# A change to a kernel

A Trainium2 kernel in raw Bass. Each change is traced through the code before it is run; then its result is given, and at the end why.

## The inputs

The reference program's inputs, by name, type and shape:

~~~text
L0_attn_a_x: float32 [1, 2048, 128]
L0_attn_a_Wq: float32 [128, 128]
L0_attn_a_Wk: float32 [128, 128]
L0_attn_a_Wv: float32 [128, 128]
L0_attn_b_Wq: float32 [128, 128]
L0_attn_b_bq: float32 [128]
L0_attn_b_Wk: float32 [128, 128]
L0_attn_b_bk: float32 [128]
L0_attn_b_Wv: float32 [128, 128]
L0_attn_b_bv: float32 [128]
L0_attn_b_Wp: float32 [128, 128]
L0_attn_b_bp: float32 [128]
L0_ffn_Wr: float32 [128, 8]
L0_ffn_br: float32 [8]
L0_ffn_W1: float32 [8, 128, 512]
L0_ffn_b1: float32 [8, 512]
L0_ffn_W2: float32 [8, 512, 128]
L0_ffn_b2: float32 [8, 128]
L1_attn_a_in_proj_w: float32 [512, 128]
L1_attn_a_conv_w: float32 [256, 1, 4]
L1_attn_a_conv_b: float32 [256]
L1_attn_a_x_proj_w: float32 [64, 256]
L1_attn_a_dt_proj_w: float32 [256, 64]
L1_attn_a_dt_proj_b: float32 [256]
L1_attn_a_A_log: float32 [256]
L1_attn_a_D: float32 [256]
L1_attn_a_out_proj_w: float32 [128, 256]
L1_attn_b_W_DQ: float32 [128, 32]
L1_attn_b_b_DQ: float32 [32]
L1_attn_b_W_UQ: float32 [32, 1024]
L1_attn_b_b_UQ: float32 [1024]
L1_attn_b_W_DKV: float32 [128, 32]
L1_attn_b_b_DKV: float32 [32]
L1_attn_b_W_UK: float32 [32, 1024]
L1_attn_b_b_UK: float32 [1024]
L1_attn_b_W_UV: float32 [32, 1024]
L1_attn_b_b_UV: float32 [1024]
L1_attn_b_W_QR: float32 [32, 256]
L1_attn_b_b_QR: float32 [256]
L1_attn_b_W_KR: float32 [128, 32]
L1_attn_b_b_KR: float32 [32]
L1_attn_b_W_O: float32 [1024, 128]
L1_attn_b_b_O: float32 [128]
L1_ffn_kernel: float32 [128, 128]
L1_ffn_bias: float32 [128]
L1_ffn_a: float32 [128, 16]
L1_ffn_b: float32 [16, 128]
L2_attn_a_W_in: float32 [128, 512]
L2_attn_a_conv_w: float32 [256, 1, 3]
L2_attn_a_conv_b: float32 [256]
L2_attn_a_W_B: float32 [256, 16]
L2_attn_a_W_C: float32 [256, 16]
L2_attn_a_A: float32 [16]
L2_attn_a_D: float32 [256]
L2_attn_a_W_out: float32 [256, 128]
L2_attn_b_wq: float32 [16, 128, 8]
L2_attn_b_bq: float32 [16, 1, 8]
L2_attn_b_wk: float32 [16, 128, 8]
L2_attn_b_bk: float32 [16, 1, 8]
L2_attn_b_wv: float32 [16, 128, 8]
L2_attn_b_bv: float32 [16, 1, 8]
L2_attn_b_wo: float32 [128, 128]
L2_attn_b_bo: float32 [128]
L2_ffn_wi: float32 [512, 128]
L2_ffn_bi: float32 [512]
L2_ffn_wo: float32 [128, 512]
L2_ffn_bo: float32 [128]
L2_ffn_lora_A: float32 [8, 16, 128]
L2_ffn_lora_B: float32 [8, 512, 16]
L2_ffn_gate_w: float32 [8, 128]
L2_ffn_gate_b: float32 [8]
L3_attn_a_Wq: float32 [128, 128]
L3_attn_a_Wk: float32 [128, 128]
L3_attn_a_Wv: float32 [128, 128]
L3_attn_a_Wkl: float32 [128, 128]
L3_attn_a_Wvl: float32 [128, 128]
L3_attn_a_haar_Wk: float32 [4, 8, 8]
L3_attn_a_haar_Wv: float32 [4, 8, 8]
L3_attn_a_haar_scale: float32 [4]
L3_attn_a_Wg: float32 [128, 256]
L3_attn_a_bg: float32 [128]
L3_attn_a_Wgo: float32 [1, 128]
L3_attn_a_bgo: float32 [1]
L3_attn_a_Wo: float32 [128, 128]
L3_attn_a_bo: float32 [128]
L3_attn_b_w_qkv: float32 [128, 384]
L3_attn_b_w_out: float32 [128, 128]
L3_attn_b_b_out: float32 [128]
L3_attn_b_mask_logits: float32 [5]
L3_ffn_gate_w: float32 [128, 8]
L3_ffn_gate_b: float32 [8]
L3_ffn_w1: float32 [8, 128, 512]
L3_ffn_b1: float32 [8, 512]
L3_ffn_w2: float32 [8, 512, 128]
L3_ffn_b2: float32 [8, 128]
~~~

## The kernel

This version passes the check below. Parts that the changes do not touch are left out, as marked.

~~~python
from contextlib import ExitStack
import numpy as np
import concourse.bass as bass
from concourse import mybir
F32 = mybir.dt.float32
BF16 = mybir.dt.bfloat16
ACT = mybir.ActivationFunctionType
ALU = mybir.AluOpType
AX = mybir.AxisListType
P = 128
T = 2048
D = 128
NT = T // P
CW = 512
NC = T // CW
TPC = CW // P
# ... lines 17 to 39 left out
    def sb(self, name, shape, dt=F32):
        return self.stack.enter_context(self.nc.sbuf_tensor(f"{self.name}_{name}", shape, dt))
# ... lines 42 to 47 left out
    def __init__(self, rows, rest, jobs, Vt, Wv, bv=None, turned=None, task=None):
        self.rows, self.rest, self.jobs, self.turned, self.Vt, self.Wv, self.bv, self.task = rows, rest, jobs, turned, Vt, Wv, bv, task
def residual_and_norm(g, pairs=None, bias=None, routed=False, first=False, jobs=(), jobs_ready=None, tables_in=None, heads=None, router=None, tokens=None):
# ... lines 51 to 53 left out
    with Stage(g, "norm") as st:
# ... lines 55 to 61 left out
        XB = 2 if tokens is None else NC
# ... lines 63 to 108 left out
        def first_part(act, n):
            if heads.turned is not None:
                act.wait_ge(turned, n + 1)
                act.activation(part(0, n), of(heads.rest, n), ACT.Identity).then_inc(first_done, 1)
# ... lines 113 to 116 left out
        def less_first(dve, n):
            dve.wait_ge(first_done, n + 1)
            rest = of(heads.rest, n)
            if heads.turned is not None:
                dve.tensor_tensor(rest, rest, part(0, n), ALU.subtract).then_inc(first_less, 1)
# ... lines 122 to 128 left out
        def second_part(act, n):
            act.wait_ge(on_dve if heads.turned is None else first_less, n + 1)
            act.activation(part(1, n), of(heads.rest, n), ACT.Identity).then_inc(second_done, 1)
        def less_second(dve, n):
            dve.wait_ge(second_done, n + 1)
            rest = of(heads.rest, n)
            dve.tensor_tensor(rest, rest, part(1, n), ALU.subtract).then_inc(second_less, 1)
# ... lines 136 to 139 left out
        with nc.Block() as block:
# ... lines 141 to 300 left out
            def _(pool):
# ... lines 302 to 312 left out
                def turn(n):
                    pool.wait_ge(on_dve, 2 * n + 2)
                    pool.tensor_tensor(of(heads.rest, n), of(heads.rest, n), of(heads.turned, n), ALU.add).then_inc(turned, 1)
                def third_part(n):
                    pool.wait_ge(second_less, n + 1)
                    pool.tensor_copy(part(2, n), of(heads.rest, n)).then_inc(third_done, 1)
# ... lines 319 to 495 left out
E_N = 8
# ... lines 497 to 499 left out
def split3(ch, dve, parts, value, rest):
    ch.link(dve.tensor_copy(parts[0], value))
    ch.link(dve.tensor_tensor(rest, value, parts[0], ALU.subtract))
    ch.link(dve.tensor_copy(parts[1], rest))
    ch.link(dve.tensor_tensor(rest, rest, parts[1], ALU.subtract))
    ch.link(dve.tensor_copy(parts[2], rest))
# ... lines 506 to 526 left out
    rows = 19
# ... lines 528 to 577 left out
    at = result_rows(n)
# ... lines 579 to 584 left out
def routed_experts(g, probability, name, b2):
    nc, W, v, X = g.nc, g.W, g.logits, g.X
    tokens, results = g.scratch["tokens"], g.scratch["results"]
    S, PICKS = SLOT_TILES, 2 * NT
    QUARTERS, PARTS = 4, 3
    PQ = PICKS // QUARTERS
    WB, XB, YB, AHEAD = 3, 10, 12, 8
# ... lines 592 to 595 left out
    with Stage(g, "routed") as st:
# ... lines 597 to 608 left out
        both = st.sb("both", [P, E_N, NT], BF16)
        upto, first = st.sb("upto", [P, E_N, NT]), st.sb("first", [P, E_N, NT])
# ... lines 611 to 616 left out
        place = st.sb("place", [P, 2, PICKS])
# ... lines 618 to 653 left out
        with nc.Block() as block:
# ... lines 655 to 804 left out
            def _(dve):
# ... lines 806 to 827 left out
                dve.tensor_tensor(in_tile[:], W["slot_tiles"].unsqueeze(1).to_broadcast([P, PICKS, S]),
                                  place[:, 0, :].unsqueeze(2).to_broadcast([P, PICKS, S]), ALU.is_equal).then_inc(in_tile_ready, 1)
                for q in range(QUARTERS):
# ... lines 831 to 834 left out
                    dve.tensor_tensor(lane[:, n, :], W["lanes"].unsqueeze(1).to_broadcast([P, PQ, P]),
                                      place[:, 1, n].unsqueeze(2).to_broadcast([P, PQ, P]), ALU.is_equal).then_inc(lane_ready, 1)
# ... lines 837 to 869 left out
                if not probability:
                    dve.wait_ge(gates_made, 2)
                    dve.tensor_reduce(gates[:], gate_table[:, 0:PARTS * S].rearrange("p (a s) -> p s a", s=S), AX.X, ALU.add).then_inc(gates_ready, 1)
# ... lines 873 to 902 left out
SETS = 3
ROW = DH + 1
SCALE = 1.0 / float(np.sqrt(DH))
def exp_steps(causal):
    if causal:
        which = [[(j, c, c) for c in range(NC)] for j in range(4)]
        which += [[(4 + i, 1, 1), (4 + i, 2, 2), (4 + i, 3, 3), (12 + i, 3, 4)] for i in range(4)]
        which += [[(8 + i, 2, 2), (8 + i, 3, 3), (9 + i, 2, 5), (9 + i, 3, 4)] for i in (0, 2)]
    else:
        which = [[(j, c, c) for c in range(NC)] for j in range(NT)]
# ... lines 913 to 915 left out
        for j, c, place in tiles:
# ... lines 917 to 922 left out
def max_units(causal):
# ... lines 924 to 926 left out
    whole = [(8 + n, 0, 1024, False) for n in range(8)]
    pairs = [(whole[4 + n], diagonal[(0, 8, 1, 9)[n]]) for n in range(4)]
    pairs += [(diagonal[low + at], diagonal[9 - low + at]) for low in (2, 3, 4) for at in (0, 8)]
    units = []
    while len(units) < 24:
        if len(units) in SINGLES:
# ... lines 933 to 939 left out
class HeadRows:
# ... lines 941 to 950 left out
        self.FILLED = 16 * sets
# ... lines 952 to 963 left out
    def copy_keys(self, eng, a):
        for i, b in enumerate(self.places[1]):
            if a == b:
                eng.dma_start(self.ks[0][DH * i:DH * (i + 1), :], self.k[a][0:DH, :]).then_inc(self.rows_in[0], 16)
# ... lines 968 to 985 left out
    n, at = 3 - a, (0, 3, 5)[a] * DH
# ... lines 987 to 989 left out
    n, at = 3 - a, (0, 3, 5)[a] * DH
# ... lines 991 to 994 left out
    rows = slice(h * DH, (h + 1) * DH)
# ... lines 996 to 1003 left out
def head_loop(g, Vt, attnT, rows, causal):
    nc = g.nc
    groups, S = exp_steps(causal)
# ... lines 1007 to 1009 left out
    units = max_units(causal)
    U = len(units)
    SB, PS = 3, 12
    AHEAD = 7 if causal else 8
# ... lines 1014 to 1025 left out
    with Stage(g, "heads") as st:
# ... lines 1027 to 1038 left out
        m, mrest = st.sb("m", [P, NT]), st.sb("mrest", [P, NT])
        mparts = st.sb("mparts", [P, 3, NT], BF16)
        mT = [st.sb(f"mT{i}", [3 * NT, P], BF16) for i in range(2)]
        m_in = [st.sem(f"m_in{i}") for i in range(SETS)]
# ... lines 1043 to 1062 left out
        with nc.Block() as block:
# ... lines 1064 to 1077 left out
            def _(sp):
# ... lines 1079 to 1090 left out
                def put_maxima(sp, h):
                    sp.wait_ge(ex_done, turned(h) + 1)
                    sp.dma_start(qs[h % SETS][TWICE:SUM_ROWS, :], mT[h % 2][:]).then_inc(m_in[h % SETS], 16)
# ... lines 1094 to 1099 left out
                sp.wait_ge(rows.filled, rows.FILLED)
# ... lines 1101 to 1123 left out
            def _(pe):
                def max_pass(xs):
# ... lines 1126 to 1140 left out
                    for x in xs:
                        _i, _half, w, diag = units[x % U]
                        if diag:
                            pe.matmul(mps[x % 2][:, w - P:w], g.ident_bf[:], g.mask_q[:], start=False, stop=True).then_inc(mx_ready, 1)
                def turn_max(h):
# ... lines 1146 to 1149 left out
                    pe.transpose(sps[e % SB][:, 0:P // 2].bitcast(BF16)[0:3 * NT, :], mparts[:].rearrange("p a t -> p (a t)"),
                                 g.ident_bf[:]).then_inc(sc_ready, 1)
                def scores(h, n, j, c, off, _place):
                    e = entry(h, n)
                    if n == 0:
                        pe.wait_ge(m_in[h % SETS], m_there(h))
# ... lines 1156 to 1161 left out
                    for low in range(0, P if diag else 0, QUAD):
                        ins = pe.matmul(sps[e % SB][low:low + QUAD, 0:P], g.ident_bf[:, low:low + QUAD], g.mask_k[:], start=False, stop=True,
                                        tile_position=(0, low))
                    ins.then_inc(sc_ready, 1)
                def product(h, s):
# ... lines 1167 to 1174 left out
                    for n, j, c, off, place in groups[s]:
                        row = 32 * (c if place < NC else place - NC)
                        p = pslot[(h * S + n) % PS][:, 0:CW - off]
                        if causal and (s == 0 or place >= NC):
# ... lines 1179 to 1186 left out
                while x < U + FIRST // 2:
# ... lines 1188 to 1190 left out
                while x < U + FIRST:
# ... lines 1192 to 1194 left out
                for h in range(HEADS):
                    for s, group in enumerate(groups):
                        for tile_of in group:
                            n = tile_of[0]
                            scores(h, *tile_of)
                            while x < due(h, n):
                                both = causal and x % U not in SINGLES
# ... lines 1202 to 1207 left out
                        late.append((h * S + group[-1][0], (h, s)))
                for _n, which in late:
                    product(*which)
                pe.wait_ge(inverted, 1)
                pe.wait_ge(spread_in, 16)
                pe.wait_ge(mx_taken, HEADS * U)
# ... lines 1214 to 1217 left out
            def _(act):
                def copy_max(h):
                    e = turned(h)
                    act.wait_ge(sc_ready, e + 1)
                    if h >= 2:
                        act.wait_ge(m_in[(h - 2) % SETS], m_there(h - 2))
                    act.activation(mT[h % 2][:], sps[e % SB][:, 0:P // 2].bitcast(BF16)[0:3 * NT, :], ACT.Identity).then_inc(ex_done, 1)
# ... lines 1225 to 1236 left out
                act.dma_start(qs[0][TWICE:SUM_ROWS, :], mT[0][:]).then_inc(m_in[0], 16)
# ... lines 1238 to 1253 left out
            def _(dve):
                def join_max(h):
                    dve.wait_ge(mx_taken, U * (h + 1))
# ... lines 1257 to 1265 left out
                for x in range(HEADS * U):
                    h, u = divmod(x, U)
                    i, half, w, _d = units[u]
# ... lines 1269 to 1294 left out
        rows = HeadRows(mem.enter_context(Stage(g, "head_rows")), SETS, TWICE, g.minus[0:3, :], True)
# ... lines 1296 to 1301 left out
        head_loop(g, Vt, attnT, rows, causal=False)
# ... lines 1303 to 1307 left out
        rows = HeadRows(mem.enter_context(Stage(g, "head_rows")), SETS, TWICE, g.minus[0:3, :], True)
# ... lines 1309 to 1326 left out
        head_loop(g, Vt, attnT, rows, causal=True)
# ... lines 1328 to 1333 left out
        rows = HeadRows(mem.enter_context(Stage(g, "head_rows")), SETS, TWICE, g.minus[0:3, :], True)
# ... lines 1335 to 1373 left out
        head_loop(g, Vt, attnT, rows, causal=False)
# ... lines 1375 to 1400 left out
        both = st.sb("both", [P, 2, DI])
# ... lines 1402 to 1729 left out
def lora_experts(g):
    nc, nT, yT, W, ready = g.nc, g.nT, g.yT, g.W, g.loaded["L2f"]
    BANKS, UNITS = 4, NC * NF
    with ExitStack() as stages:
# ... lines 1734 to 1737 left out
        st = stages.enter_context(Stage(g, "lora"))
# ... lines 1739 to 1748 left out
        with nc.Block() as block:
            @block.tensor
            def _(pe):
# ... lines 1752 to 1767 left out
                def first(u):
# ... lines 1769 to 1789 left out
                for u in range(UNITS):
# ... lines 1791 to 1794 left out
                    first(u)
# ... lines 1796 to 1807 left out
            def _(act):
# ... lines 1809 to 1811 left out
                def relu(u, which, there, done):
# ... lines 1813 to 1816 left out
                    act.activation(hr[which][u % 2][:], hps[u % BANKS][:], ACT.Relu, bias=W["L2f_bi"][:, f:f + 1]).then_inc(done, 1)
# ... lines 1818 to 1826 left out
            def _(dve):
                out = Chain(dve, o_ready)
                def masked(c, which):
                    dve.wait_ge(e_ready, 2 * c + which + 1)
                    dve.tensor_tensor(am[which][:, chunk(c)], aT[:, chunk(c)], eps[:], ALU.mult).then_inc(am_ready, 1)
# ... lines 1832 to 1851 left out
MLA_H, DC, DK = 8, 32, 128
MLA_SCALE = 1.0 / float(np.sqrt(DK + DC))
KC = 2 * DC
TRIPLE = 3 * DC
def latent_attention(g):
    nc, W, ready, nT = g.nc, g.W, g.loaded["L1b"], g.nT
    with Stage(g, "mla_mem") as mem:
        keys = mem.sb("keys", [P, T])
# ... lines 1860 to 1865 left out
        with Stage(g, "mla_loop_mem") as lm:
# ... lines 1867 to 1870 left out
            q_side = [lm.sb(f"q_side{i}", [P, CW], BF16) for i in range(2)]
            minus = lm.sb("minus", [P, P], BF16)
            residual_and_norm(g, *g.pending, jobs=[Job(keys, [(W["L1b_Wk2"], nT)], W["L1b_bk2"]),
                                                   Job(cq, [(W["L1b_Wq"], nT)], W["L1b_bq"])], jobs_ready=ready)
            with Stage(g, "mla_prep") as st:
                vps = st.ps("vps", [P, NT, DC])
                gps = st.ps("gps", [P, MLA_H, DC + 1])
# ... lines 1878 to 1883 left out
                def copies(rows, source):
                    return [(maps[rows, :, :].rearrange("p h (r a) -> p h r a", r=4), source[:, :, 0:DC].unsqueeze(2).to_broadcast([DC, MLA_H, 4, DC])),
                            (tilt[rows, :], source[:, :, DC])]
                with nc.Block() as block:
                    @block.tensor
                    def _(pe):
                        uq, uk, uv, wo = (W[f"L1b_{n}"].rearrange("p (h j) -> p h j", h=MLA_H) for n in ("UQ1T", "UKT", "UVT", "WO"))
                        for h in range(MLA_H):
                            for low in (0, KC):
                                ins = pe.matmul(gps[low:low + DC, h, :], uk[:, h, :], uq[:, h, :], start=True, stop=True, tile_position=(0, low))
                        ins.then_inc(g_ready, 1)
                        for i in range(NT):
                            ins = pe.matmul(vps[:, i, :], nT[:, tile(i)], W["L1b_Wk"][:, 0:DC], start=True, stop=True)
# ... lines 1897 to 1905 left out
                    def _(pool):
                        pool.memset(minus[:], -1.0).then_inc(cleared, 1)
                        for t in q_side:
                            pool.memset(t[:], 0.0).then_inc(cleared, 1)
                        pool.wait_ge(cleared, 3)
                        for c in range(NC):
                            r = slice(DC * c, DC * (c + 1))
                            pool.tensor_copy(queries[r, :], cq[r, chunk(c)]).then_inc(copied, 1)
                    @block.vector
                    def _(dve):
# ... lines 1916 to 1919 left out
                        dve.memset(Vt[:, :, DC:2 * DC], 1.0)
                        dve.memset(rough_q[TRIPLE:TRIPLE + 3, :], 1.0)
                        dve.wait_ge(g_ready, 1)
                        for low in (0, KC):
                            for out, value in copies(slice(low, low + DC), gps[low:low + DC, :, :]):
# ... lines 1925 to 1930 left out
                        dve.tensor_tensor(Vt[:, :, 0:DC], vps[:], W["L1b_bkv"].unsqueeze(1).to_broadcast([P, NT, DC]), ALU.add)
# ... lines 1932 to 1938 left out
                    def _(act):
                        for low in (DC, KC + DC):
                            for out, value in copies(slice(low, low + DC), rope[low:low + DC]):
# ... lines 1942 to 1951 left out
            latent_head_loop(g, kh, queries, rough_q, q_side, minus, keys, maps, tilt, Vt, pc)
        residual_and_norm(g, [(pc[0], Bm[:, 0, :]), (pc[1], Bm[:, 1, :])], ybias[:])
def latent_head_loop(g, kh, queries, rough_q, q_side, minus, keys, maps, tilt, Vt, pc):
    nc = g.nc
    S = NT * 2
    U = NT * 2
    RING = 3
    SLOTS = 6
# ... lines 1960 to 1965 stand in the diff
    DIRECT = 12
    ADDS = DIRECT - 1
    PARTS = 3 * NT
    LASTH = MLA_H - 1
    K_ROWS = TRIPLE + 3
    with Stage(g, "latent_heads") as st:
        ring = [st.ps(f"ring{i}", [P, 2 * CW]) for i in range(RING)]
        ops = st.ps("ops", [P, CW])
        misc = st.ps("misc", [P, CW])
        tps = misc[:, 0:P // 2].bitcast(BF16)
        tilt_rows = misc[:].bitcast(BF16)
        rough_k = [st.sb(f"rough_k{i}", [P, T], BF16) for i in range(2)]
        tiltT = st.sb("tiltT", [PARTS, MLA_H, P], BF16)
# ... lines 1979 to 1981 left out
        STAGED = 2 * (MLA_H - KEPT)
# ... lines 1983 to 1987 left out
        kh_in = [st.sem(f"kh_in{i}") for i in range(3)]
        tilt_rest = pslot[0][:, 0:P].rearrange("p (h t) -> p h t", h=MLA_H)
        tilt_parts = pslot[1][:].bitcast(BF16)[:, 0:MLA_H * PARTS].rearrange("p (h a t) -> p h a t", h=MLA_H, a=3)
# ... lines 1991 to 1997 stand in the diff
        (k_ready, k_copied, k_rounded, k_rest, sc_ready, ex_done, pv_done, z_done, mx_ready, mx_taken, m_split,
         m_turned, m_copied, o_copied, o_out, dve_done, dve_cleared) = (st.sem(n) for n in (
             "k_ready", "k_copied", "k_rounded", "k_rest", "sc_ready", "ex_done", "pv_done", "z_done",
             "mx_ready", "mx_taken", "m_split", "m_turned", "m_copied", "o_copied", "o_out", "dve_done", "dve_cleared"))
        tilt_ready, tilt_split_done, tilt_split, tilt_turned, tilt_scaled, tilt_copied = (st.sem(n) for n in (
            "tilt_ready", "tilt_split_done", "tilt_split", "tilt_turned", "tilt_scaled", "tilt_copied"))
# ... lines 2004 to 2006 left out
        def rows_of(h):
            return pc[h // 4][DC * (h % 4):DC * (h % 4 + 1), :]
        def slot(p, h):
            return pslot[(S * h + p) % SLOTS]
        def sums_done(h):
            return (added_last, 0) if h == LASTH else (added, ADDS * h)
        def taken(eng, p, h):
            if p // 2 < DIRECT:
# ... lines 2015 to 2035 stand in the diff
            return ring[home[place[which]]]
        def bank(which, x):
            return pair_of(which)[:, x * CW:(x + 1) * CW]
        freed = {place["score", h, p]: (ex_done, S * h + p + 1) for h in range(MLA_H) for p in range(S)}
        freed.update({place["max", h, u]: (mx_taken, U * h + u + 1) for h in range(MLA_H) for u in range(U)})
        freed.update({place["keys", h, x]: (k_rest, 2 * h + x + 1) for h in range(KEPT) for x in range(2)})
# ... lines 2042 to 2049 stand in the diff
            done, base = sums_done(h)
            eng.wait_ge(ex_done, S * h + 2 * j + x + 1)
            if j > 1:
                eng.wait_ge(done[x], base + j - 1)
            so_far = slot(x, h)[:] if j == 1 else psum[h % 2][:, x, :]
            eng.tensor_tensor(psum[h % 2][:, x, :], so_far, slot(2 * j + x, h)[:], ALU.add).then_inc(done[x], 1)
        with nc.Block() as block:
            @block.sync
            def _(sp):
                def store(sp, h):
                    sp.wait_ge(o_divided, h + 1)
                    for c in range(NC if h + 1 < MLA_H else 2):
# ... lines 2062 to 2074 stand in the diff
                    h, at = KEPT + i // 2, half_of(i % 2)
                    sp.wait_ge(staged_made, 2 * i + 2)
                    sp.dma_start(g.scratch["latent_keys"][h][:, at], staged[i % 4][0:DC, :]).then_inc(staged_out[i % 4], 16)
                    sp.wait_ge(staged_rest, i + 1)
                    sp.dma_start(g.scratch["latent_rough"][h][:, at], staged_rough[i % 4][0:TRIPLE, :]).then_inc(staged_rough_out[i % 4], 16)
# ... lines 2080 to 2088 stand in the diff
                        for i in range(4):
                            sp.wait_ge(staged_rough_out[i], 16 * STAGED // 4)
                    if h + 2 < MLA_H:
                        sp.wait_ge(sc_ready, 2 * S * h + 1)
# ... lines 2093 to 2100 left out
            def _(pool):
                for i in range(STAGED):
                    low = staged_rough[i % 4][DC:KC, :]
                    pool.wait_ge(staged_made, 2 * i + 2)
                    pool.tensor_tensor(low, staged[i % 4][DC:KC, :], low, ALU.subtract).then_inc(staged_rest, 1)
                for i in range(4):
                    pool.wait_ge(staged_rough_out[i], 16 * STAGED // 4)
                for h in range(LASTH):
# ... lines 2109 to 2114 left out
            def _(pe):
                def make_keys(h, pair):
                    wait_for_banks(pe, ("keys", h, pair))
                    for x in range(2):
                        half = slice(KC * x, KC * (x + 1))
                        pe.matmul(bank(("keys", h, pair), x), maps[half, h, :], keys[half, chunk(2 * pair + x)], start=True, stop=True).then_inc(k_ready, 1)
                def max_pair(h, u):
                    i, pair = u % NT, u // NT
                    if i == 0:
                        if h < KEPT:
                            pe.wait_ge(k_rest, 2 * h + pair + 1)
# ... lines 2126 to 2128 left out
                    for x in range(2):
                        ins = pe.matmul(bank(("max", h, u), x), rough_q[0:K_ROWS, tile(i)], rough_k[h % 2][0:K_ROWS, chunk(2 * pair + x)],
                                        start=True, stop=True)
                    ins.then_inc(mx_ready, 1)
                def turn_max(h):
# ... lines 2134 to 2143 stand in the diff
                            pe.wait_ge(kh_in[h % 3], 16 * NC * (h // 3 + (0 if h % 3 < KEPT else 1)))
                    wait_for_banks(pe, ("score", h, p))
                    for x in range(2):
                        c = 2 * (p % 2) + x
                        r = slice(DC * c, DC * (c + 1))
                        pe.matmul(bank(("score", h, p), x), kh[h % 3][r, tile(p // 2)], queries[r, :], start=True, stop=False,
                                  tile_position=(DC * c, 0))
                    for x in range(2):
                        c = 2 * (p % 2) + x
                        r = slice(DC * c, DC * (c + 1))
                        pe.matmul(bank(("score", h, p), x), minus[r, :], q_side[h % 2][r, :], start=False, stop=True,
                                  tile_position=(DC * c, 0)).then_inc(sc_ready, 1)
                def product(h, j):
# ... lines 2157 to 2165 left out
                    if j >= DIRECT:
                        for c in range(NC):
                            pe.matmul(misc[DC * c:DC * (c + 1), :], Vt[:, 0, DC:2 * DC], at[c], start=(j == DIRECT), stop=False,
                                      tile_position=(0, DC * c))
                    for c in range(NC):
                        ins = pe.matmul(ops[DC * c:DC * (c + 1), :], Vt[:, j, 0:DC], at[c], start=(j == 0), stop=(j == NT - 1),
                                        tile_position=(0, DC * c))
                    ins.then_inc(pv_done, 1)
                def denominators(h):
                    done, base = sums_done(h)
                    for x in range(2):
                        pe.wait_ge(done[x], base + ADDS)
                    for c in range(NC):
                        ins = pe.matmul(misc[DC * c:DC * (c + 1), :], Vt[:, 0, DC:2 * DC],
# ... lines 2180 to 2193 stand in the diff
                for pair in range(2):
                    make_keys(1, pair)
                for u in range(2, U):
# ... lines 2197 to 2207 stand in the diff
                    for p in range(S):
                        scores(h, p)
                        if p % 2:
                            for unit in maxima_at(h, p - 1):
# ... lines 2212 to 2219 left out
                            denominators(h - 1)
                        if h + 1 < MLA_H and p == TURNED:
                            turn_max(h + 1)
                product(LASTH, NT - 1)
# ... lines 2224 to 2233 stand in the diff
                    act.wait_ge(k_ready, 2 * (2 * KEPT + i + 1))
                    if i == 0:
                        act.wait_ge(tilt_split, 1)
                    if i >= 4:
                        act.wait_ge(staged_rough_out[i % 4], 16 * (i // 4))
                    act.activation(staged_rough[i % 4][0:TRIPLE, :], source[0:TRIPLE, :], ACT.Identity).then_inc(staged_made, 1)
                    if i >= 4:
                        act.wait_ge(staged_out[i % 4], 16 * (i // 4))
                    act.activation(staged[i % 4][0:KC, :], source[0:KC, :], ACT.Identity).then_inc(staged_made, 1)
# ... lines 2243 to 2262 stand in the diff
                act.wait_ge(tilt_scaled, 1)
                for h in range(MLA_H):
                    for p in range(S):
                        n = S * h + p
# ... lines 2267 to 2281 left out
                take_product(LASTH)
                act.wait_ge(o_divided, MLA_H)
                for c in range(2, NC):
                    act.dma_start(rows_of(LASTH)[:, chunk(c)], osb[DC * c:DC * (c + 1), :]).then_inc(o_late, 16)
                act.wait_ge(o_late, 32)
            @block.vector
            def _(dve):
                LINKS = 6
                def split_tilt():
                    dve.wait_ge(tilt_ready, 1)
                    value = ops[:, 0:MLA_H * NT].rearrange("p (t h) -> p h t", h=MLA_H)
                    ch = Chain(dve, tilt_split_done)
                    split3(ch, dve, [tilt_parts[:, :, a, :] for a in range(3)], value, tilt_rest)
                    dve.nop().then_inc(tilt_split, 1)
# ... lines 2296 to 2302 stand in the diff
                    dve.tensor_reduce(mx[:, u % NT, u // NT:u // NT + 1], pair_of(("max", h, u))[:], AX.X, ALU.max).then_inc(mx_taken, 1)
                def split_max(h):
# ... lines 2305 to 2311 stand in the diff
                    at = misc[:, piece * CW // 4:(piece + 1) * CW // 4]
                    dve.reciprocal(at, at).then_inc(o_inverted, 1)
                def divide(h):
                    dve.wait_ge(o_inverted, 4 * (h + 1))
                    dve.wait_ge(o_copied, h + 1)
                    dve.tensor_tensor(osb[:], misc[:], osb[:], ALU.mult).then_inc(o_divided, 1)
                dve.memset(mparts[:], 0.0).then_inc(dve_cleared, 1)
                split_tilt()
                for pair in range(2):
                    rest_of_keys(0, pair)
                dve.wait_ge(dve_cleared, 1)
                for u in range(2):
                    maximum(0, u)
                for pair in range(2):
# ... lines 2326 to 2334 stand in the diff
                        if p % 2:
                            for q in (p - 1, p):
                                for unit in maxima_at(h, q):
                                    maximum(*unit)
                                    if unit[1] == U - 1:
                                        split_max(unit[0])
                        if h == LASTH and LAG <= p < 2 * DIRECT + LAG and (p - LAG) // 2:
# ... lines 2342 to 2349 left out
                for piece in range(4):
                    invert(LASTH, piece)
                divide(LASTH)
# ... lines 2353 to 2363 left out
NINE_IN = 16 * 4
LOCAL_SETS = 5
DIRECT = 2
DIRECT_IN = 16 * 6
LOCAL_FILLED = 4
def local_head_loop(g, Vt, attnT, rows_of):
# ... lines 2370 to 2372 left out
    LEAD, LAG = 8, 2
    def rows_there(h):
        first = DIRECT_IN if h % LOCAL_SETS < DIRECT else NINE_IN + (16 if h % LOCAL_SETS == LOCAL_FILLED else 0)
        return first + NINE_IN * (h // LOCAL_SETS)
    def m_there(h):
        return 16 * (h // LOCAL_SETS + 1)
    def due(n):
        return min(N, n + 1 + G + LEAD, G + 2 + 2 * (n + 1))
    TURN_AT = {2: 1, 4: 2}
    TURN_AT.update({G * h - 5: h for h in range(3, HEADS)})
    with Stage(g, "local_heads") as st:
# ... lines 2384 to 2395 left out
        mrest = st.sb("mrest", [P, NT])
        mparts = st.sb("mparts", [P, 3, NT], BF16)
        mT = [st.sb(f"mT{i}", [3 * NT, P], BF16) for i in range(2)]
        m_in = [st.sem(f"m_in{i}") for i in range(LOCAL_SETS)]
        o_out, o_more = [st.sem(f"o_out{i}") for i in range(2)], [st.sem(f"o_more{i}") for i in range(2)]
        (dve_cleared, sc_ready, ex_done, pv_done, mx_ready, mx_taken, m_split, m_turned, m_copied, o_copied, spread_in,
         inverted, spread_done, joined, v_shifted) = (st.sem(n) for n in (
             "dve_cleared", "sc_ready", "ex_done", "pv_done", "mx_ready", "mx_taken", "m_split", "m_turned",
# ... lines 2404 to 2412 left out
        with nc.Block() as block:
            @block.gpsimd
            def _(pool):
# ... lines 2416 to 2418 left out
                def split(h):
                    pool.wait_ge(mx_taken, G * (h + 1))
                    if h:
                        pool.wait_ge(m_turned, h)
                    split3(ch, pool, [mparts[:, a, :] for a in range(3)], m[h % 2][:], mrest[:])
# ... lines 2424 to 2432 left out
            def _(sp):
                def load(sp, h):
                    load_nine(g, sp, h, qs[h % LOCAL_SETS], ks[h % LOCAL_SETS], rows_in[h % LOCAL_SETS])
                def put_maxima(sp, h):
                    sp.wait_ge(m_copied, h + 1)
                    sp.dma_start(qs[h % LOCAL_SETS][PAIRS * DH:PAIRS * DH + 3, :], mT[h % 2][:]).then_inc(m_in[h % LOCAL_SETS], 16)
# ... lines 2439 to 2441 left out
                sp.wait_ge(rows_of.filled, rows_of.FILLED)
# ... lines 2443 to 2466 left out
            def _(pe):
                def max_group(n):
# ... lines 2469 to 2475 left out
                    for low in range(0, P, STRIP):
                        pe.matmul(bank[low:low + STRIP, 0:TPC * NEAR], g.ident_bf[:, low:low + STRIP], seen[:], start=True, stop=False,
# ... lines 2478 to 2485 left out
                def turn_max(h):
# ... lines 2487 to 2489 left out
                    pe.transpose(turned[:], mparts[:].rearrange("p a t -> p (a t)"), g.ident_bf[:]).then_inc(m_turned, 1)
                def scores(n):
                    h, x = divmod(n, G)
                    q, k = qs[h % LOCAL_SETS][0:PAIRS * DH + 3, :], ks[h % LOCAL_SETS][0:PAIRS * DH + 3, :]
                    if x == 0:
                        pe.wait_ge(m_in[h % LOCAL_SETS], m_there(h))
# ... lines 2496 to 2498 left out
                    for low in range(0, P, STRIP):
                        pe.matmul(s[low:low + STRIP, :], g.ident_bf[:, low:low + STRIP], seen[:], start=True, stop=False, tile_position=(0, low))
# ... lines 2501 to 2543 left out
            def _(act):
                def copy_max(h):
                    act.wait_ge(m_turned, h + 1)
                    if h >= 2:
                        act.wait_ge(m_in[(h - 2) % LOCAL_SETS], m_there(h - 2))
                    act.activation(mT[h % 2][:], turned[:], ACT.Identity).then_inc(m_copied, 1)
# ... lines 2550 to 2557 left out
                act.dma_start(qs[0][PAIRS * DH:PAIRS * DH + 3, :], mT[0][:]).then_inc(m_in[0], 16)
# ... lines 2559 to 2603 left out
RING = 5
# ... lines 2605 to 2670 left out
def linear_levels(g, qp, qtok, ntok, Wc, tri, means, own_head, fixed_in, glob):
    nc, nT = g.nc, g.nT
    with Stage(g, "linear") as st:
        tps = [st.ps(f"tps{i}", [P, 2 * CW]) for i in range(2)]
# ... lines 2675 to 2681 left out
        ktok = [st.sb(f"ktok{i}", [P, 2, P]) for i in range(RING)]
        v1 = [st.sb(f"v1_{i}", [P, 2, VH + HEADS]) for i in range(RING)]
# ... lines 2684 to 2697 left out
        LEAD = 6
        def carried(n):
            return (NT - 1) * (n // NT) + n % NT
        def of(ring, n):
            return ring[(n // 2) % RING][:, n % 2, :]
        with nc.Block() as block:
            @block.tensor
            def _(pe):
# ... lines 2706 to 2726 left out
                def prefix(n):
# ... lines 2728 to 2730 left out
                    for x in range(2):
                        ins = pe.matmul(tps[n % 2][:, chunk(x)], tri, prod[n % 3][:, chunk(x)], start=True, stop=True)
# ... lines 2733 to 2749 left out
                for p in range(LEAD // 2):
# ... lines 2751 to 2753 left out
                for n in range(STEPS):
# ... lines 2755 to 2759 left out
                    if n % 2 == 0 and n + LEAD < STEPS:
                        keys_values((n + LEAD) // 2)
                    if n % TPC == 1 and NT <= n + LEAD + 1 < STEPS:
                        mean_group((n + LEAD + 1) // TPC)
# ... lines 2764 to 2768 left out
            def _(act):
                def key_halves(p):
# ... lines 2771 to 2776 left out
                    if p >= RING:
                        act.wait_ge(den_ready, 2 * (p - RING) + 2)
                        act.wait_ge(state_summed, carried(2 * (p - RING) + 1) + (0 if (2 * (p - RING) + 1) % NT == NT - 1 else 1))
                    act.activation(v1[p % RING][:, :, 0:VH], kvps[:, :, P:2 * P], ACT.Identity).then_inc(v_ready, 1)
# ... lines 2781 to 2797 left out
                act.wait_ge(ones_set, RING)
                for p in range(LEAD // 2):
                    key_halves(p)
                for n in range(STEPS):
                    if n >= 2 and (n - 2) % NT:
                        copy_earlier(n - 2)
                    if n % 2 == 0 and n + LEAD < STEPS:
                        key_halves((n + LEAD) // 2)
                    if n % TPC == 1 and NT <= n + LEAD + 1 < STEPS:
                        copy_mean((n + LEAD + 1) // TPC)
# ... lines 2808 to 2810 left out
            def _(dve):
                def queries(n):
                    return qtok[:, tile(n % NT)].rearrange("p (h d) -> p h d", d=DH)
                def times_queries(n):
# ... lines 2815 to 2817 left out
                    dve.tensor_tensor(terms[n % 4][:, 0:VH, 0:DH].rearrange("p (e h) d -> p e h d", h=HEADS),
                                      tps[n % 2][:].rearrange("p (e h d) -> p e h d", h=HEADS, d=DH),
# ... lines 2820 to 2859 left out
            def _(pool):
                def keys(p):
                    pool.wait_ge(rounded, 2 * p + 2)
                    pool.wait_ge(r_ready, p + 1)
                    if p >= RING:
                        pool.wait_ge(den_ready, 2 * (p - RING) + 2)
                        pool.wait_ge(state_summed, carried(2 * (p - RING) + 1) + (0 if (2 * (p - RING) + 1) % NT == NT - 1 else 1))
                    pool.tensor_tensor(ktok[p % RING][:], e[p % 2][:], r[p % 2][:], ALU.add).then_inc(k_ready, 1)
# ... lines 2868 to 2893 left out
                pool.wait_ge(ones_set, RING)
                for p in range(2):
                    keys(p)
                for n in range(STEPS):
                    products(n)
                    if n % 2 and n + 3 < STEPS:
                        keys((n + 3) // 2)
# ... lines 2901 to 2991 left out
SCRATCH = [("latent_keys", (MLA_H, DC, T), F32), ("latent_rough", (MLA_H, 3 * DC, T), BF16), ("q_parts", (5, P, T), BF16), ("k_parts", (3, P, T), BF16),
           ("tokens", (T, D), F32), ("results", (2 * T + SLOT_TILES * P, D), F32)]
def layout(a):
    groups = {}
    def put(group, name, rows):
        rows = np.asarray(rows)
        groups.setdefault(group, []).append((name, rows.reshape(rows.shape[0], -1)))
# ... lines 2999 to 3081 left out
    rope = np.concatenate([b["W_QR"], b["b_QR"][None]]).reshape(DC + 1, MLA_H, DC).transpose(2, 1, 0).reshape(DC, MLA_H * (DC + 1))
# ... lines 3083 to 3091 left out
    for level in range(LEVELS):
        for n in ("haar_Wk", "haar_Wv"):
# ... lines 3094 to 3096 left out
            haar.append(full[:, by_column] if n == "haar_Wv" else full)
# ... lines 3098 to 3162 left out
def shape_constants():
# ... lines 3164 to 3181 left out
    pair = np.zeros((3 * P, 32))
# ... lines 3183 to 3196 left out
        def sb(name, shape, dt=F32):
            return ctx.enter_context(nc.sbuf_tensor(name, shape, dt))
# ... lines 3199 to 3213 left out
        at = 0
        for name, rows, cols in const_cols:
# ... lines 3216 to 3221 left out
        g.ident_bf = sb("ident_bf", [P, P], BF16)
# ... lines 3223 to 3251 left out
                    dve.tensor_copy(t[0:32, :], g.W["pair"][:, i * P:(i + 1) * P])
# ... lines 3253 to 3298 left out
        at = 0
        for _, rows in members:
# ... lines 3301 to 3306 left out
    at, const_cols = 0, []
# ... lines 3308 to 3319 left out
~~~

## The check

Each version is built for the chip and then run in the instruction-level simulator with its race detector on. The run must end, and the outputs must be finite and agree with the reference within bounds. A version can fail by a data race, a semaphore race, a deadlock, NaN or inf, wrong values, a read of memory that it has not written, or a refusal by the build. The simulator fills memory that was never written with NaN and refuses most reads of bytes that still belong to an earlier tile.

## Change 1, to the kernel above

~~~diff
--- before.py
+++ after.py
@@ -1960,6 +1960,8 @@
     AHEAD = 10
     SUMS = 9
     KEPT = 2
+    LEAD = 4
+    FILLED = (AHEAD - LEAD)
     TURNED = 25
     LAG = 3
     INVERT = (11, 12, 13, 14)
@@ -1991,7 +1993,7 @@
         osb = st.sb("osb", [P, CW])
         mx = st.sb("mx", [P, NT, 2])
         m, mrest = misc[:, P:P + NT], misc[:, P + NT:P + 2 * NT]
-        mparts = st.sb("mparts", [P, P // NT, NT], BF16)
+        mparts = st.sb("mparts", [P, P], BF16)
         mT = [st.sb(f"mT{i}", [P, P], BF16) for i in range(2)]
         m_in = [st.sem(f"m_in{i}") for i in range(2)]
         tilt_in = [st.sem(f"tilt_in{i}") for i in range(2)]
@@ -2015,21 +2017,36 @@
                 done, base = sums_done(h)
                 eng.wait_ge(done[p % 2], base + max(1, p // 2))
         def maxima_at(h, p):
-            v = h * U + p + AHEAD
-            return [(1 + v // U, v % U)] if v < U * LASTH else []
+            j = p // 2
+            if h == 0 and j < FILLED:
+                vs = [LEAD + 3 * j] if p % 2 == 0 else [LEAD + 3 * j + 1, LEAD + 3 * j + 2]
+            else:
+                vs = [h * U + p + AHEAD]
+            return [(1 + v // U, v % U) for v in vs if v < U * LASTH]
         STAGE_AT = {4 + 2 * i: i for i in range(STAGED)}
-        passes = [("keys", 0, 0), ("keys", 0, 1)] + [("max", 0, u) for u in range(2)] + [("keys", 1, 0), ("keys", 1, 1)]
-        for u in range(2, U):
-            passes += [("keys", KEPT + STAGE_AT[u] // 2, STAGE_AT[u] % 2)] if u in STAGE_AT else []
+        passes = [("keys", 0, 0), ("keys", 0, 1)] + [("max", 0, u) for u in range(2)] + [("keys", 1, 0), ("keys", 1, 1)] + [("max", 0, u) for u in (2, 3)]
+        home = [n % RING for n in range(len(passes))]
+        for u in range(4, U):
+            if u in STAGE_AT:
+                passes.append(("keys", KEPT + STAGE_AT[u] // 2, STAGE_AT[u] % 2))
+                home.append((STAGE_AT[u] + 2) % RING)
             passes.append(("max", 0, u))
-        passes += [("max", 1, u) for u in range(AHEAD)]
-        home = [n % RING for n in range(len(passes))]
+            home.append((home[-1] + 1) % RING)
+        for u in range(LEAD):
+            passes.append(("max", 1, u))
+            home.append((home[-1] + 1) % RING)
+        named = {home[-3]: 0, home[-2]: 2, home[-1]: 1}
+        home = [named[n] for n in home]
+        first = 0
         for h in range(MLA_H):
             for j in range(NT):
                 units = maxima_at(h, 2 * j) + maxima_at(h, 2 * j + 1)
                 passes += [("score", h, 2 * j), ("score", h, 2 * j + 1)] + [("max", *unit) for unit in units]
-                first = j % 2
-                home += [first, 2, 1 - first, first] if units else [(2 * j) % RING, (2 * j + 1) % RING]
+                if units:
+                    home += [first, 2] + [1 - first, first, 1 - first][:len(units)]
+                    first = first if len(units) == 3 else 1 - first
+                else:
+                    home += [(2 * j) % RING, (2 * j + 1) % RING]
         place = {which: n for n, which in enumerate(passes)}
         previous = [max((m for m in range(n) if home[m] == home[n]), default=None) for n in range(len(passes))]
         def pair_of(which):
@@ -2042,8 +2059,11 @@
         freed.update({place["keys", KEPT + i // 2, i % 2]: (staged_made, 2 * i + 2) for i in range(STAGED)})
         assert sorted(freed) == list(range(len(passes)))
         def wait_for_banks(pe, which):
-            if previous[place[which]] is not None:
-                pe.wait_ge(*freed[previous[place[which]]])
+            old = previous[place[which]]
+            if old is not None:
+                pe.wait_ge(*freed[old])
+                if passes[old][0] == "keys" and passes[old][1] < KEPT:
+                    pe.wait_ge(k_copied, 2 * passes[old][1] + passes[old][2] + 1)
         def half_of(pair):
             return slice(2 * CW * pair, 2 * CW * (pair + 1))
         def add_pair(eng, h, j, x):
@@ -2062,13 +2082,13 @@
                         q = DC * c
                         sp.dma_start(rows_of(h)[:, chunk(c)], osb[q:q + DC, :]).then_inc(o_out, 16)
                 def load_tilt(h):
+                    sp.wait_ge(tilt_copied, 1 if h < 2 else 2)
                     sp.dma_start(rough_k[h % 2][TRIPLE:K_ROWS, :], tiltT[:, h, :]).then_inc(tilt_in[h % 2], 16)
                 def load_keys(h):
                     for c in range(NC):
                         sp.dma_start(kh[h % 3][DC * c:DC * (c + 1), :], g.scratch["latent_keys"][h]).then_inc(kh_in[h % 3], 16)
                 def load_rough(h):
                     sp.dma_start(rough_k[h % 2][0:TRIPLE, :], g.scratch["latent_rough"][h]).then_inc(tilt_in[h % 2], 16)
-                sp.wait_ge(tilt_copied, 1)
                 load_tilt(0)
                 load_tilt(1)
                 for i in range(STAGED):
@@ -2080,9 +2100,7 @@
                 for h in range(MLA_H):
                     sp.wait_ge(m_copied, h + 1)
                     for c in range(NC):
-                        for a in range(3):
-                            at = a * NT + TPC * c
-                            sp.dma_start(q_side[h % 2][DC * c + a:DC * c + a + 1, :], mT[h % 2][at:at + TPC, :]).then_inc(m_in[h % 2], 16)
+                        sp.dma_start(q_side[h % 2][DC * c:DC * c + 3, :], mT[h % 2][3 * TPC * c:3 * TPC * (c + 1), :]).then_inc(m_in[h % 2], 16)
                     if h == 0:
                         for i in range(4):
                             sp.wait_ge(staged_out[i], 16 * STAGED // 4)
@@ -2134,10 +2152,10 @@
                     pe.wait_ge(m_split, h + 1)
                     if h >= 2:
                         pe.wait_ge(o_divided, h - 1)
-                    pe.transpose(tps, mparts[:].rearrange("p a t -> p (a t)"), g.ident_bf[:]).then_inc(m_turned, 1)
+                    pe.transpose(tps, mparts[:], g.ident_bf[:]).then_inc(m_turned, 1)
                 def scores(h, p):
                     if p == 0:
-                        pe.wait_ge(m_in[h % 2], 16 * 3 * NC * (h // 2 + 1))
+                        pe.wait_ge(m_in[h % 2], 16 * NC * (h // 2 + 1))
                         if h < KEPT:
                             pe.wait_ge(k_copied, 2 * h + 2)
                         else:
@@ -2180,14 +2198,16 @@
                                         psum[h % 2][:, c // 2, (c % 2) * CW:(c % 2 + 1) * CW],
                                         start=False, stop=True, tile_position=(0, DC * c))
                     ins.then_inc(z_done, 1)
-                for pair in range(2):
-                    make_keys(0, pair)
                 for t in range(NT):
                     ins = pe.matmul(ops[:, 8 * t:8 * (t + 1)], keys[0:KC, tile(t)], tilt[0:KC, :], start=True, stop=True)
                 ins.then_inc(tilt_ready, 1)
+                for pair in range(2):
+                    make_keys(0, pair)
                 pe.wait_ge(tilt_split, 1)
                 for h in range(MLA_H):
                     ins = pe.transpose(tilt_rows[0:PARTS, h * P:(h + 1) * P], tilt_parts[:, h].rearrange("p a t -> p (a t)"), g.ident_bf[:])
+                    if h == 1:
+                        ins.then_inc(tilt_turned, 1)
                 ins.then_inc(tilt_turned, 1)
                 for u in range(2):
                     max_pair(0, u)
@@ -2197,11 +2217,11 @@
                     if u in STAGE_AT:
                         make_keys(KEPT + STAGE_AT[u] // 2, STAGE_AT[u] % 2)
                     max_pair(0, u)
-                for u in range(AHEAD // 2):
+                for u in range(2):
                     max_pair(1, u)
-                pe.wait_ge(tilt_copied, 1)
+                pe.wait_ge(tilt_copied, 2)
                 turn_max(0)
-                for u in range(AHEAD // 2, AHEAD):
+                for u in range(2, LEAD):
                     max_pair(1, u)
                 pe.wait_ge(tilt_scaled, 1)
                 for h in range(MLA_H):
@@ -2224,10 +2244,12 @@
                 denominators(LASTH)
             @block.scalar
             def _(act):
-                def take_keys(h, pair):
+                def round_keys(h, pair):
                     at, n = half_of(pair), 2 * h + pair + 1
                     act.wait_ge(k_ready, 2 * n)
                     act.activation(rough_k[h % 2][0:TRIPLE, at], pair_of(("keys", h, pair))[0:TRIPLE, :], ACT.Identity).then_inc(k_rounded, 1)
+                def copy_keys(h, pair):
+                    at = half_of(pair)
                     act.activation(kh[h % 3][:, at], pair_of(("keys", h, pair))[:], ACT.Identity).then_inc(k_copied, 1)
                 def stage_keys(i):
                     source = pair_of(("keys", KEPT + i // 2, i % 2))
@@ -2243,20 +2265,26 @@
                 def copy_max(h):
                     act.wait_ge(m_turned, h + 1)
                     if h >= 2:
-                        act.wait_ge(m_in[h % 2], 16 * 3 * NC * (h // 2))
+                        act.wait_ge(m_in[h % 2], 16 * NC * (h // 2))
                     act.activation(mT[h % 2][:], tps, ACT.Identity).then_inc(m_copied, 1)
                 def take_product(h):
                     act.wait_ge(pv_done, NT * (h + 1))
                     if h:
                         act.wait_ge(o_out, 16 * NC * h)
                     act.activation(osb[:], ops[:], ACT.Identity).then_inc(o_copied, 1)
-                for pair in range(2):
-                    take_keys(0, pair)
+                round_keys(0, 0)
+                round_keys(0, 1)
+                rows = tilt_rows[0:PARTS, :].rearrange("p (h q) -> p h q", q=P)
                 act.wait_ge(tilt_turned, 1)
-                act.activation(tiltT[:], tilt_rows[0:PARTS, :].rearrange("p (h q) -> p h q", q=P), ACT.Identity).then_inc(tilt_copied, 1)
+                act.activation(tiltT[:, 0:2, :], rows[:, 0:2, :], ACT.Identity).then_inc(tilt_copied, 1)
+                copy_keys(0, 0)
+                copy_keys(0, 1)
+                act.wait_ge(tilt_turned, 2)
+                act.activation(tiltT[:, 2:MLA_H, :], rows[:, 2:MLA_H, :], ACT.Identity).then_inc(tilt_copied, 1)
                 act.activation(tilt_bias[:], ops[:, 0:MLA_H * NT].rearrange("p (t h) -> p h t", h=MLA_H), ACT.Identity, scale=MLA_SCALE).then_inc(tilt_scaled, 1)
                 for pair in range(2):
-                    take_keys(1, pair)
+                    round_keys(1, pair)
+                    copy_keys(1, pair)
                 for i in range(STAGED):
                     stage_keys(i)
                 copy_max(0)
@@ -2296,7 +2324,6 @@
                 def rest_of_keys(h, pair):
                     dve.wait_ge(k_rounded, 2 * h + pair + 1)
                     low = rough_k[h % 2][DC:KC, half_of(pair)]
-                    dve.wait_ge(k_copied, 2 * h + pair + 1)
                     dve.tensor_tensor(low, pair_of(("keys", h, pair))[DC:KC, :], low, ALU.subtract).then_inc(k_rest, 1)
                 def maximum(h, u):
                     dve.wait_ge(mx_ready, U * h + u + 1)
@@ -2305,7 +2332,9 @@
                     dve.wait_ge(mx_taken, U * (h + 1))
                     ch = Chain(dve, dve_done, base=LINKS * h)
                     ch.link(dve.tensor_reduce(m, mx[:], AX.X, ALU.max))
-                    split3(ch, dve, [mparts[:, a, :] for a in range(3)], m, mrest)
+                    by_chunk = mparts[:, 0:PARTS].rearrange("p (c a t) -> p c a t", c=NC, a=3)
+                    whole, rest = (at.rearrange("p (c t) -> p c t", c=NC) for at in (m, mrest))
+                    split3(ch, dve, [by_chunk[:, :, a, :] for a in range(3)], whole, rest)
                     assert ch.n == LINKS
                     dve.nop().then_inc(m_split, 1)
                 def invert(h, piece):
@@ -2326,9 +2355,9 @@
                     rest_of_keys(1, pair)
                 for u in range(2, U):
                     maximum(0, u)
-                dve.wait_ge(tilt_copied, 1)
+                dve.wait_ge(tilt_copied, 2)
                 split_max(0)
-                for u in range(AHEAD):
+                for u in range(LEAD):
                     maximum(1, u)
                 for h in range(MLA_H):
                     for p in range(S):
~~~

### Trace

1. Diff, in order.
   - `LEAD = 4`, `FILLED = 6`.
   - `mparts` goes from [P, 8, 16] to [P, 128].
   - `maxima_at`, `passes` and `home` are re-laid over the three ring pairs.
   - `wait_for_banks` gains a `k_copied` wait for keys of heads 0 and 1.
   - `load_tilt` waits `tilt_copied` 1 or 2.
   - The `q_side` DMAs drop from 12 to 4 per head, and the `m_in` counts follow.
   - PE issues the tilt matmuls before `make_keys(0, …)`. `tilt_turned` is incremented after h == 1 and again after h == 7.
   - The PE and DVE lead loops become `LEAD` units.
   - `take_keys` splits into `round_keys` and `copy_keys`. The `tiltT` copy is cut into heads 0:2 and 2:8.
   - `rest_of_keys` loses its `k_copied` wait.
   - `split_max` writes `mparts` in (c, a, t) order.

2. Are head 1's maxima each emitted once? Before the loop come units 0 to 3. With h = 0, j = 0 gives v = 4; 5, 6. j = 3 gives 13; 14, 15. j = 5 gives 19; 20, 21. At p = 12, v = 12 + 10 = 22, so the sequence is continuous. The last is h = 6, p = 21: 192 + 21 + 10 = 223 < 224. PE and DVE walk the same function, so `mx_ready` and `mx_taken` agree.

3. Do the ring homes hold? The first eight passes are keys00:0, keys01:1, max0:2, max1:0, keys10:1, keys11:2, max2:0, max3:1. At u = 4 the staged keys take (0+2)%3 = 2 and max4 takes 0. max5 takes 1, and at u = 6 staged keys 1 take 0 and max6 takes 1. The last `STAGE_AT` value is i = 11 at u = 26, home 13%3 = 1, then max26 at 2. The last three lead units take consecutive homes, so `named` has three distinct keys and maps them to 0, 2, 1.

   In the loop, j = 0 gives scores at 0 and 2 and maxima at 1, 0, 1. With three units `first` stays 0. j = 6 has two units: homes 0, 2, 1, 0, and `first` becomes 1. Each pass waits on the freeing event of the earlier user of its home. These waits point only to earlier passes, so a cycle is not visible.

4. Does losing the DVE wait let PE overwrite keys before ACT copies them? max1 (home 0) follows keys00 and keys10 (home 1) follows keys01. `wait_for_banks` waits `k_rest` and also `k_copied, 2 * h + pair + 1`: values 1 and 2. max3 after keys10 waits 3. Overwriting is closed by that added line.

5. Shape and count of the maxima: `by_chunk` holds c, a, t with 4·3·4 = 48 columns. The transpose puts chunk c in rows 12c to 12c+11, in order a then t. The DMA moves 12×128 into 3×512, both 1536 elements, and row a receives its four 128-wide pieces. Heads 0, 2, … add 4·16 = 64 to `m_in`, matching `16 * NC * (h // 2 + 1)`. Columns 48 to 127 are cleared by `dve.memset(mparts[:], 0.0)`.

6. Can the start deadlock? PE does the tilt matmuls, then keys 00 and 01, then waits `tilt_split`. DVE's `split_tilt` needs only `tilt_ready`. ACT rounds both pairs with `k_ready` 2 and 4, then waits `tilt_turned` 1, which PE gives after its second transpose. `copy_keys` follows, `tilt_copied` 1 releases `load_tilt(0)` and `load_tilt(1)`, and the second half comes at `tilt_turned` 2. Both increments come from PE and each wait has one meaning. This does progress.

7. Can ACT read `misc` while PE is still writing it? `misc` is [P, 512] fp32, 2 KiB per partition: one bank. `tilt_rows = misc[:].bitcast(BF16)` puts head h at bytes 256h to 256h+255, all eight heads in that bank, partitions 0 to 47. PE now issues h = 0, 1 and `ins.then_inc(tilt_turned, 1)`, then goes straight on to h = 2…7 with no wait.
   ACT, at `act.wait_ge(tilt_turned, 1)`, runs `tiltT[:, 0:2, :]` from `rows[:, 0:2, :]`: bytes 0 to 511 of the bank, same partitions. The bytes are disjoint, yet the bank and quadrants 0 and 1 are the same.
   The Trainium skill (PSUM — Partial Sum Buffer) says TensorE writing and ScalarE reading one bank and quadrant together raises a collision even at disjoint columns. Before the change, the only increment followed h = 7, so ACT could not enter the bank during the writes. Nothing now orders the six transposes against that read.

8. Could timing separate them? ACT needs `k_ready` 4 and two roundings before the wait. PE's transposes wait on DVE's five-operation split. ACT may well already be waiting when the second transpose completes, with six transposes still queued behind it. If ACT is late, the overlap can vanish, but no semaphore says so.

9. `rest_of_keys(1, 0)`: DVE waits `k_rounded` 3, then reads partitions 32 to 63 of the pair in PSUM. ACT issues `copy_keys(1, 0)`, reading all partitions of the same two banks, right after the rounding. The removed `dve.wait_ge(k_copied, …)` had kept these apart. The same skill page counts reads against reads as a collision too. A byte-based detector would not call two reads a race; still, this is a second exposure, and it recurs for pair 1.

10. Remaining places: `split_max(0)` writes `misc` columns 128 onward, which overlaps the tilt rows; `tilt_copied` 2 on DVE closes that. `turn_max(0)` on PE waits 2 as well. `ops` is read for `tilt_bias` before `tilt_scaled`, for which PE waits before the main loop.

11. Weighing: indices, counts and shapes close. What stays open is the `misc` bank, written by PE for heads 2 to 7 while ACT reads heads 0 and 1, met early in the stage, followed by the paired ACT and DVE reads of the key banks. The forecast is a PSUM bank conflict, with doubt as to whether the check treats disjoint columns of one bank as conflicting.

Verdict before the run: it fails with a data race (chance of passing: 40 in 100).

### Result

The version failed with a data race.

~~~text
PsumBankConflict: PSUM bank conflict (core 0): Activation READ(21_latent_heads_misc) and the earlier PE WRITE(21_latent_heads_misc) both use PSUM bank 7, partitions 0-31, and nothing orders them: the earlier instruction is PE instruction #6487 and engine Activation is only synchronized with PE instructions through #6481.
Prior Instruction I-20009 :  PE Matmult out=[dt.bfloat16@21_latent_heads_misc_set+896:[[1024, 48], [1, 128]]] in=[dt.bfloat16@ident_bf_set:[[128, 128], [1, 128]], dt.bfloat16@21_latent_heads_p1_set+336:[[2048, 128], [1, 48]]] start_tensor_calc=True stop_tensor_calc=True is_transpose=True tile_size=(128, 64) tile_position=(0, 0)  update:S[21_latent_heads_tilt_turned]++1
Current Instruction I-22999 : ACT Activation wait:S[21_latent_heads_tilt_turned]>=1 out=[dt.bfloat16@21_latent_heads_tiltT_set:[[1024, 48], [1, 256]]] in=[dt.bfloat16@21_latent_heads_misc_set:[[1024, 48], [1, 256]], 0, 1, 0] func=ActivationFunctionType.Identity  update:S[21_latent_heads_tilt_copied]++1
~~~

## Trying a fix

Step 7 found this fault. PE instruction #6487, the `tilt_turned` increment after h == 7 (offset 896), is unordered with ACT's bank 7 read, synchronized only through #6481. PE must wait for the early copy. Step 9's ACT and DVE key-bank reads need ordering too; `k_rest` before `copy_keys` supplies it.

~~~diff
--- before.py
+++ after.py
@@ -2209,4 +2209,5 @@
                     if h == 1:
                         ins.then_inc(tilt_turned, 1)
+                        pe.wait_ge(tilt_copied, 1)
                 ins.then_inc(tilt_turned, 1)
                 for u in range(2):
@@ -2251,4 +2252,5 @@
                 def copy_keys(h, pair):
                     at = half_of(pair)
+                    act.wait_ge(k_rest, 2 * h + pair + 1)
                     act.activation(kh[h % 3][:, at], pair_of(("keys", h, pair))[:], ACT.Identity).then_inc(k_copied, 1)
                 def stage_keys(i):
~~~

PE stays out of `misc` until `tilt_copied` 1, which ACT reaches without needing the later transposes. `copy_keys` follows the subtraction on the same pair, which needs only `k_rounded`, so neither wait closes a cycle: for head 1, the two maxima before `rest_of_keys(1, 0)` need only head 0's copies and `load_tilt(0)`. Later increments of both semaphores follow the counted ones. Left-out waits and the changed ring schedule or `q_side` DMAs could still hide a second fault. Chance of passing: 84 in 100.

The patched version passed the check.

The run confirms that the two waits together pass; neither was tested alone, and the patched version was not run on a chip. The patch cures the fault and gives up overlap of the six later transposes with ACT's early copy. For the `misc` fault, a single increment after h == 7 would also do, provided that ACT's `act.wait_ge(tilt_turned, 2)` goes too; left in, it would never be met. "need only head 0's copies and `load_tilt(0)`" is false: `max_pair(0, 0)` also waits `k_rest` 1, which DVE gives earlier in its own order, so no cycle follows. The `load_tilt(0)` part guesses at left-out lines.

## Why change 1 failed

The rule that decides the case is the PSUM page's: two engines, one a TensorE writer and the other a reader, may not be in one bank and 32-partition quadrant together, whatever columns they touch. Before the change, the one increment after the loop kept ACT out until every transpose had completed.

A chip would be harmed if the two overlapped in time: the PSUM page measures `PSUM_COLLISION` and wrong data in the reader, at disjoint columns too. No version was run on a chip.

The trace in hindsight. The forecast was right. Step 7 decided it, and it holds. The result settles the doubt of step 11: the check does treat disjoint columns of one bank as a conflict.

Step 9's second exposure, DVE and ACT both reading the key banks, was not reported, and no run tested it alone. It also touches head 0, which the step leaves out: `rest_of_keys(0, 0)` and `copy_keys(0, 0)` are likewise unordered once `tilt_split` is past. The patched version does not have it: `copy_keys` gains `act.wait_ge(k_rest, 2 * h + pair + 1)`, so each subtraction ends its read before the copy of the same pair starts.

To carry over. When a semaphore increment is moved earlier so that a reader can start on part of a PSUM tile, check whether the writes still to come fall in the same bank and 32-partition quadrant with nothing to order them against the read, since disjoint bytes do not separate two engines there.
